# A change to a kernel

A Trainium2 kernel in raw Bass. Each change is traced through the code before it is run; then its result is given, and at the end why.

## The inputs

From the reference program:

~~~python
kernel_name = 'mk_prb_d1_jaxref_r8_9cd6d6'
~~~

The reference program's inputs, by name, type and shape:

~~~text
L0_attn_x: float32 [32, 256, 128]
L0_attn_W_x: float32 [256, 128]
L0_attn_b_x: float32 [256]
L0_attn_W_g: float32 [256, 128]
L0_attn_b_g: float32 [256]
L0_attn_conv_w: float32 [256, 1, 3]
L0_attn_conv_b: float32 [256]
L0_attn_A_raw: float32 [256, 16]
L0_attn_B_ssm: float32 [256, 16]
L0_attn_C_ssm: float32 [256, 16]
L0_attn_W_dt: float32 [256, 128]
L0_attn_b_dt: float32 [256]
L0_attn_W_out: float32 [128, 256]
L0_attn_b_out: float32 [128]
L0_attn_ln_g: float32 [128]
L0_attn_ln_b: float32 [128]
L0_ffn_W1: float32 [8, 128, 512]
L0_ffn_b1: float32 [8, 512]
L0_ffn_W2: float32 [8, 512, 128]
L0_ffn_b2: float32 [8, 128]
~~~

## The kernel

This version passes the check below. Parts that the changes do not touch are left out, as marked.

~~~python
from contextlib import ExitStack
import concourse.bass as bass
from concourse import mybir
ALU = mybir.AluOpType
ACT = mybir.ActivationFunctionType
AX_X = mybir.AxisListType.X
F32 = mybir.dt.float32
F32R = mybir.dt.float32r
BF16 = mybir.dt.bfloat16
I32 = mybir.dt.int32
U32 = mybir.dt.uint32
P = 128
Q = 32
NQ = P // Q
FT = 256
EPS = 1e-5
SOFT = 20.0
DT_MIN, DT_MAX = 0.001, 2.0
def ssm_moe_layer(nc, x, W_x, b_x, W_g, b_g, conv_w, conv_b, A_raw, B_ssm, C_ssm, W_dt, b_dt,
                  W_out, b_out, ln_g, ln_b, W1, b1, W2, b2, out):
    B, L, D = x.shape
    H, S = A_raw.shape
    E, _, DFF = W1.shape
    assert D == P and H % P == 0 and DFF % P == 0 and L % P == 0
    NTOK = B * L
    NT = NTOK // P
    HB = H // P
    KB = DFF // P
    NC = L // Q
    BC = B * NC
    CH = 512
    NCH = NTOK // CH
    TPC = CH // P
    NG = P // NQ
    NPAIR = HB * NG // 2
    PPB = NG // 2
    MAXT = (NTOK + E * (FT - 1)) // FT
    ROWS = (MAXT + 2) * FT
    PIECES = [0, NT // 8, NT // 2, NT]
    QT = len(PIECES) - 1
    NACT = [6, 16, 21]
    XT8 = NT // 8
    GB = 4
    NGATE = B // GB
    FH = FT // P
    NPM = 6
    AVF = 3
    NYP = 8
    with ExitStack() as ctx:
        def sb(name, shape, dt=F32):
            return ctx.enter_context(nc.sbuf_tensor(name, shape, dt))
        def sem(name):
            return ctx.enter_context(nc.semaphore(name))
        xs_dram = nc.dram_tensor("sorted_tokens", [ROWS, D], F32).ap()
        ys_dram = nc.dram_tensor("sorted_outputs", [ROWS, D], F32).ap()
        RA = sb("RA", [P, NTOK])
        RB = sb("RB", [P, HB, NTOK])
        RC = sb("RC", [P, HB, NTOK])
        XN = RA[:, :].rearrange("p (t d) -> p t d", d=D)
        UT = [RA[:, :].rearrange("p (g c) -> p g c", g=NG), RC[:, 0, :].rearrange("p (g c) -> p g c", g=NG)]
        YT = [RC[:, 1, :], RA[:, :]]
        INTRA = RB[:, 0, :].rearrange("p (g m) -> p g m", m=P)
        NGRP = HB * NG
        INJ = RB[:, 1, 0:NGRP * NQ * S].rearrange("p (g m) -> p g m", m=NQ * S)
        READ = RB[:, 1, NGRP * NQ * S:NGRP * NQ * S + NPAIR * P].rearrange("p (r m) -> p r m", m=P)
        RR = sb("RR", [P, 7 * CH], F32R)
        xh = [RR[:, s * CH:(s + 1) * CH] for s in range(2)]
        xl = [RR[:, (2 + s) * CH:(3 + s) * CH] for s in range(2)]
        PW = RR[:, 4 * CH:4 * CH + 2 * 3 * HB * P].rearrange("p (v j m) -> p v j m", v=2, m=P)
        W1h = [RR[:, o * DFF:(o + 1) * DFF] for o in (0, 1, 4)]
        W1l = [RR[:, o * DFF:(o + 1) * DFF] for o in (2, 3, 5)]
        XT = RR[:, 6 * DFF:6 * DFF + 2 * FT]
        XTF = sb("XTF", [P, FT])
        AR = sb("AR", [P, 11 * CH])
        xin = [AR[:, s * CH:(s + 1) * CH].rearrange("p (t d) -> p t d", d=D) for s in range(2)]
        mb = [AR[:, (2 + s) * CH:(3 + s) * CH] for s in range(2)]
        eb = [AR[:, (4 + s) * CH:(5 + s) * CH] for s in range(2)]
        junk = AR[:, 6 * CH:7 * CH]
        W2S = [AR[:, s * DFF:(s + 1) * DFF].rearrange("p (k d) -> p k d", k=KB) for s in range(3)]
        RAWX = sb("RAWX", [P, DFF])
        W1RAW = [AR[:, 3 * CH:4 * CH], AR[:, 9 * CH:10 * CH], AR[:, 10 * CH:11 * CH], RAWX[:, :]]
        def raw_slot(k):
            return k + 1 if k < 2 else 0 if k % 2 == 0 else 3
        def raw_loads(k):
            return sum(raw_slot(j) == raw_slot(k) for j in range(k + 1))
        HID = [AR[:, (4 + 2 * n) * CH:(6 + 2 * n) * CH].rearrange("p (k t) -> p k t", k=KB) for n in range(2)]
        XSIN = AR[:, 8 * CH:8 * CH + FT].rearrange("p (h d) -> p h d", h=FH)
        YSB = AR[:, 8 * CH + FT:9 * CH].rearrange("p (h d) -> p h d", h=FH)
        TG = AR[:, 9 * CH:11 * CH]
        identity = sb("identity", [P, P])
        vrows = sb("vrows", [8 + E * KB, P])
        VC = sb("VC", [P, 8 + E * KB])
# ... lines 93 to 120 left out
        posi = sb("posi", [P, NT], U32)
# ... lines 122 to 131 left out
        FST = [sb(f"FST{k}", [P, 8, 6]) for k in range(2)]
        fs = [[sb(f"fs{n}_{k}", [P, 8]) for n in range(5)] for k in range(3)]
        o = [0]
        def carve(region, n, dt=F32):
            a = region[:, o[0]:o[0] + n]
            o[0] += n
            return a if dt == F32 else a.bitcast(dt)
        RC1 = RC[:, 1, :]
        ZERO = carve(RC1, 10 * D)
        ST = carve(RC1, NT * 6).rearrange("p (t k) -> p t k", k=6)
        lt = [carve(RC1, NT) for _ in range(12)]
        xd = carve(RC1, 2 * NT).rearrange("p (t k) -> p t k", k=2)
        ti = carve(RC1, NT, I32)
        OH = carve(RC1, E * NT // 2, BF16)
        PI = carve(RC1, E * NT)
        PA = carve(RC1, E * NT)
        ONE = carve(RC1, E * NT)
        ULT = carve(RC1, P // 2, BF16)
        ONEB = carve(RC1, P // 2, BF16)
        e9 = carve(RC1, E + 1)
        ts9 = carve(RC1, E + 1)
        e8 = [carve(RC1, E) for _ in range(5)]
        e8i = carve(RC1, E, I32)
        WRAW = carve(RC1, (3 * HB + HB) * D).rearrange("p (j d) -> p j d", d=D)
        NS2 = HB * S * (Q + 1)
        o[0] = 0
        EX = carve(RC1, NS2).rearrange("p (b s j) -> p b s j", b=HB, s=S)
        ER = carve(RC1, HB * S * Q).rearrange("p (b s j) -> p b s j", b=HB, s=S)
        KP = carve(RC1, HB * (2 * Q - 1)).rearrange("p (b j) -> p b j", b=HB)
        TA = carve(RC1, HB * (Q + 1) * Q)
        TB = carve(RC1, HB * (Q + 1) * Q)
        D0 = [AR[:, 0:2 * BC], RAWX[:, :]]
        SX = [AR[:, 2 * (n + 1) * BC:2 * (n + 2) * BC] for n in range(2)]
        NDUO = NPAIR // 2
        DPB = PPB // 2
        TB8 = 8
        NB8 = NT // TB8
        TC = TB8 * D
        def batch(region, k):
            return region[:, k * TC:(k + 1) * TC].rearrange("p (t d) -> p t d", d=D)
        NAR = NB8 // 2
        GA = [batch(AR[:, 3 * CH:], n) for n in range(NAR)] + [batch(RB[:, 0, 0:NTOK // 2], n) for n in range(NB8 - NAR)]
        TH = NTOK // 4
        VV = [batch(RB[:, 1, o4:], k) for o4 in (0, 2 * TH, TH, 3 * TH) for k in range(2)]
        assert NB8 == 8 and NG * P == NTOK // 2 and NG * NQ * S == NTOK // 4 and PPB * P == NTOK // 4
        PS = ctx.enter_context(nc.psum_tensor("PS", [P, 8, 512], F32))
        ps = [PS[:, n, :] for n in range(8)]
        lng_b = lng[:, :].rearrange("p (o d) -> p o d", o=1).broadcast_to([P, TB8, D])
        def vpsum(n, t):
            return ps[(2 * n + t // 4) % 8][:, (t % 4) * D:(t % 4 + 1) * D]
# ... lines 182 to 205 left out
        s_zero = sem("zero_tile_ready")
        s_fill = sem("sorted_tokens_cleared")
        s_oh = sem("one_hot_ready")
        s_rank = sem("ranks_ready")
        s_bnd = sem("group_bounds_ready")
        s_pos = sem("positions_ready")
        s_scat = sem("tokens_scattered")
        s_xin = [sem(f"chunk_copied_{s}") for s in range(2)]
        s_xt = [sem(f"chunk_transposed_{s}") for s in range(2)]
        s_hi = [sem(f"chunk_high_ready_{s}") for s in range(2)]
        s_lo = [sem(f"chunk_low_ready_{s}") for s in range(2)]
        s_pr = [[sem(f"projected_{n}_{hb}") for hb in range(HB)] for n in ("dt", "u", "g")]
        s_min = [sem(f"clamped_ready_{hb}") for hb in range(HB)]
# ... lines 219 to 234 left out
        s_xs = sem("sorted_tile_loaded")
        s_tt = sem("sorted_tile_transposed")
        s_xtr = sem("sorted_tile_in_place")
        s_xlo = sem("sorted_tile_low_ready")
        s_m1 = [sem(f"expert_{n}_hidden") for n in "ab"]
# ... lines 240 to 267 left out
        ZR = 10
        XSR = ROWS // P
        NZ = -(-XSR // ZR)
        YR = (ROWS - NTOK) // P
# ... lines 272 to 282 left out
        NSMALL = len(small)
        def gate_cols(n):
            return slice(n * GB * L, (n + 1) * GB * L)
        def expert_bounds(eng):
            eng.wait_ge(s_bnd, 1)
            return [0] + [eng.value_load(tsi[0:1, e:e + 1], min_val=e, max_val=MAXT) for e in range(1, E + 1)]
        block = ctx.enter_context(nc.Block())
        @block.sync
        def _(sp):
            sp.sem_inc(s_yst, 16)
            for q in range(8):
                sp.dma_start(XN[:, q * XT8:(q + 1) * XT8, :], x_v[:, q * XT8:(q + 1) * XT8, :]).then_inc(s_x[q], 16)
            for dst, src in small:
                sp.dma_start(dst, src, allow_slow_non_contiguous=True).then_inc(s_small, 16)
            sp.wait_ge(s_zero, 1)
            for n in range(NZ):
                w = min(ZR, XSR - n * ZR) * D
                sp.dma_start(xs_z[:, n * ZR * D:n * ZR * D + w], ZERO[:, 0:w]).then_inc(s_fill, 16)
            sp.dma_start(ys_dram[NTOK:ROWS, :].rearrange("(p r) d -> p (r d)", p=P)[:, 0:ZR * D], ZERO).then_inc(s_fill, 16)
# ... lines 302 to 307 left out
            for s in range(2):
                sp.dma_start(xin[s], XN[:, s * TPC:(s + 1) * TPC, :]).then_inc(s_xin[s], 16)
            sp.wait_ge(s_nrm, QT)
            sp.wait_ge(s_nra, QT)
            with sp.Fori(1, NCH // 2) as i:
                for s in range(2):
                    sp.wait_ge(s_xt[s], i)
                    sp.dma_start(xin[s], XN[:, bass.ds((i * 2 + s) * TPC, TPC), :]).then_inc(s_xin[s], 16)
            def load_w1(k):
                sp.dma_start(W1RAW[raw_slot(k)], W1[k % E]).then_inc(s_w1[raw_slot(k)], 16)
            def load_w2(k):
                sp.dma_start(W2S[k % 3], W2[k % E].rearrange("(k p) d -> p k d", p=P)).then_inc(s_w2[k % 3], 16)
                sp.dma_start(b2s[:, k % 3, :], b2[k % E:k % E + 1, :].broadcast_to([P, D])).then_inc(s_w2[k % 3], 16)
            bounds = expert_bounds(sp)
            sp.wait_ge(s_scat, 16 * NT)
            sp.dma_start(XSIN, xs_v[0]).then_inc(s_xs, 16)
            for s in range(2):
                sp.wait_ge(s_xt[s], NCH // 2)
                load_w2(s)
            sp.wait_ge(s_tt, 1)
            sp.dma_start(XSIN, xs_v[1]).then_inc(s_xs, 16)
            for hb in range(HB):
                sp.wait_ge(s_exp[hb], NCH)
                sp.wait_ge(s_dte[hb], NCH)
            load_w1(2)
            load_w1(3)
            load_w2(2)
            for g in range(E):
                if 1 <= g < E - 1:
                    sp.wait_ge(s_m2, bounds[g])
                    load_w2(g + 2)
                if 1 <= g <= E - 3:
                    if g == 1:
                        sp.wait_ge(s_ws, 3)
                    else:
                        sp.wait_ge(s_wps, g - 1)
                    load_w1(g + 3)
                with sp.Fori(bounds[g], bounds[g + 1]) as i:
                    sp.wait_ge(s_tt, i + 2)
                    sp.dma_start(XSIN, xs_v[bass.ds(i + 2, 1)].rearrange("o p h d -> p (o h) d")).then_inc(s_xs, 16)
                    sp.wait_ge(s_yad, i + 1)
                    sp.dma_start(ys_v[bass.ds(i, 1)].rearrange("o p h d -> p (o h) d"), YSB).then_inc(s_yst, 16)
            for n in range(NB8):
                if n % (NB8 // 2) == 0:
                    sp.wait_ge(s_yps, PPB if n == 0 else NPAIR)
                sp.dma_start(VV[n], x_v[:, n * TB8:(n + 1) * TB8, :]).then_inc(s_xr[n], 16)
# ... lines 354 to 359 left out
            sp.wait_ge(s_out, 16 * NB8)
        @block.gpsimd
        def _(pool):
            nc.gpsimd.memset(ZERO, 0.0).then_inc(s_zero, 1)
            nc.gpsimd.iota(jv[:, :], [[1, Q + 1]], base=0, channel_multiplier=0,
                           allow_small_or_imprecise_dtypes=True).then_inc(s_jv, 1)
            nc.gpsimd.iota(jr[:, :], [[-1, Q]], base=Q - 1, channel_multiplier=0,
                           allow_small_or_imprecise_dtypes=True).then_inc(s_jv, 1)
            nc.gpsimd.memset(identity[:, :], 0.0).then_inc(s_const, 1)
            nc.gpsimd.memset(ULT, 1.0).then_inc(s_const, 1)
            nc.gpsimd.memset(cmask[:, :], 1.0).then_inc(s_const, 1)
            pool.wait_ge(s_const, 3)
            nc.gpsimd.affine_select(out=identity[:, :], in_=identity[:, :], compare_op=ALU.not_equal, fill=1.0, base=0,
                                    pattern=[[-1, P]], channel_multiplier=1).then_inc(s_const, 1)
            nc.gpsimd.affine_select(out=ULT, in_=ULT, compare_op=ALU.is_gt, fill=0.0, base=0,
                                    pattern=[[1, P]], channel_multiplier=-1).then_inc(s_const, 1)
            nc.gpsimd.affine_select(out=cmask[:, :].rearrange("p (b c) -> p b c", c=NC),
                                    in_=cmask[:, :].rearrange("p (b c) -> p b c", c=NC), compare_op=ALU.is_gt,
                                    fill=0.0, base=0, pattern=[[0, B], [1, NC]], channel_multiplier=0).then_inc(s_const, 1)
            for q in range(QT):
                pool.wait_ge(s_nmr, q + 1)
                for t in range(PIECES[q], PIECES[q + 1] - NACT[q]):
                    ins = nc.gpsimd.tensor_scalar(XN[:, t, :], XN[:, t, :], mean[:, t:t + 1], rstd[:, t:t + 1],
                                                  ALU.subtract, ALU.mult)
                ins.then_inc(s_nrm, 1)
            pool.wait_ge(s_nrm, QT)
            pool.wait_ge(s_nra, QT)
            pool.wait_ge(s_pos, 1)
            pool.wait_ge(s_fill, 16 * (NZ + 2))
            for t in range(NT):
                nc.gpsimd.indirect_dma_start(out=xs_dram, out_offset=bass.IndirectOffsetOnAxis(ap=posi[:, t:t + 1], axis=0),
                                             in_=XN[:, t, :], in_offset=None).then_inc(s_scat, 16)
            def low_part(i):
                pool.wait_ge(s_xtr, i + 1)
                nc.gpsimd.tensor_tensor(XT[:, FT:2 * FT], XTF[:, :], XT[:, 0:FT].bitcast(F32), ALU.subtract
                                        ).then_inc(s_xlo, 1)
            bounds = expert_bounds(pool)
            low_part(0)
            for g in range(E):
                pool.wait_ge(s_w2[g % 3], 32 * (g // 3 + 1))
                pool.wait_ge(s_w2[(g + 1) % 3], 32 * ((g + 1) // 3 + 1))
                if g >= 1:
                    pool.wait_ge(s_yad, bounds[g])
                nc.gpsimd.tensor_tensor(b2p[:, :], b2s[:, g % 3, :], b2s[:, (g + 1) % 3, :], ALU.add).then_inc(s_b2, 1)
                pool.wait_ge(s_b2, 3 * g + 1)
                nc.gpsimd.tensor_scalar(b2p[:, :], b2p[:, :], 0.5, 0.0, ALU.mult, ALU.add).then_inc(s_b2, 1)
                pool.wait_ge(s_b2, 3 * g + 2)
                pool.wait_ge(s_small, 16 * NSMALL)
                nc.gpsimd.tensor_tensor(b2p[:, :], b2p[:, :], lnb[:, :], ALU.add).then_inc(s_b2, 1)
                pool.wait_ge(s_b2, 3 * g + 3)
                if 1 <= g < E - 1:
                    k = g + 2
                    pool.wait_ge(s_m2, bounds[g])
                    pool.wait_ge(s_w1[raw_slot(k)], 16 * raw_loads(k))
                    nc.gpsimd.tensor_copy(W1h[k % 3], W1RAW[raw_slot(k)]).then_inc(s_wph, 1)
                    pool.wait_ge(s_wph, k - 2)
                    nc.gpsimd.tensor_tensor(W1l[k % 3], W1RAW[raw_slot(k)], W1h[k % 3].bitcast(F32), ALU.subtract
                                            ).then_inc(s_wps, 1)
                with pool.Fori(bounds[g], bounds[g + 1]) as i:
                    low_part(i + 1)
                    pool.wait_ge(s_ysb, i + 2)
                    nc.gpsimd.tensor_tensor(YSB, YSB, b2p[:, :].rearrange("p (o d) -> p o d", o=1).broadcast_to([P, FH, D]),
                                            ALU.add).then_inc(s_yad, 1)
            def gather(n):
                for t in range(TB8):
                    nc.gpsimd.indirect_dma_start(out=GA[n][:, t, :], out_offset=None, in_=ys_dram,
                                                 in_offset=bass.IndirectOffsetOnAxis(
                                                     ap=posi[:, n * TB8 + t:n * TB8 + t + 1], axis=0)).then_inc(s_gat[n], 16)
            def base(n):
                pool.wait_ge(s_gat[n], 16 * TB8)
                pool.wait_ge(s_xr[n], 16)
                nc.gpsimd.tensor_tensor(GA[n], GA[n], VV[n], ALU.add).then_inc(s_base, 1)
            pool.wait_ge(s_yst, bounds[E] * 16 + 16)
            pool.wait_ge(s_m2, bounds[E])
            pool.wait_ge(s_xs, bounds[E] * 16 + 32)
            pool.sem_inc(s_step, 1)
            pool.wait_ge(s_mat, 1)
            for n in range(NAR):
                gather(n)
            pool.wait_ge(s_yps, PPB)
            for n in range(NAR, NB8):
                gather(n)
                if n < NAR + 2:
                    base(2 * (n - NAR))
                    base(2 * (n - NAR) + 1)
            for n in range(NAR, NB8):
                base(n)
            pool.wait_ge(s_base, NB8)
            for n in range(NB8 - 1):
                if n < NPM:
                    pool.wait_ge(s_fn, n + 1)
                    if n >= AVF:
                        pool.wait_ge(s_fp, n - AVF + 1)
                    nc.gpsimd.tensor_tensor(VV[n], VV[n], lng_b, ALU.mult).then_inc(s_fg, 1)
                pool.wait_ge(s_fg, n + 1)
                nc.gpsimd.tensor_tensor(VV[n], VV[n], GA[n], ALU.add).then_inc(s_fo, 1)
        @block.scalar
        def _(act):
# ... lines 458 to 463 left out
            def quarter(q):
                act.wait_ge(s_lnv, q + 1)
                c = slice(PIECES[q], PIECES[q + 1])
                nc.scalar.activation(lt[5][:, c], lt[1][:, c], ACT.Ln, bias=epst).then_inc(s_act, 1)
                act.wait_ge(s_act, q + 1)
                nc.scalar.activation(rstd[:, c], lt[5][:, c], ACT.Exp, scale=-0.5).then_inc(s_lny, 1)
            def normalise(q):
                act.wait_ge(s_nmr, q + 1)
                for t in range(PIECES[q + 1] - NACT[q], PIECES[q + 1]):
                    ins = nc.scalar.activation(XN[:, t, :], XN[:, t, :], ACT.Identity, scale=rstd[:, t:t + 1],
                                               bias=nmr[:, t:t + 1])
                ins.then_inc(s_nra, 1)
# ... lines 476 to 480 left out
            for n in range(3 * HB):
                nc.scalar.activation(PW[:, 0, n, :], ps[n // 4][:, (n % 4) * P:(n % 4 + 1) * P], ACT.Copy).then_inc(s_wh, 1)
            normalise(QT - 1)
            def high(s, i):
                act.wait_ge(s_xt[s], i + 1)
                if not isinstance(i, int) or i:
                    act.wait_ge(s_pr[2][HB - 1], i * 2 + (s - 1))
                nc.scalar.activation(xh[s], ps[s], ACT.Copy).then_inc(s_hi[s], 1)
            def gate_input(c, odd):
                if odd:
                    act.wait_ge(s_pr[1][HB - 1], c + 1)
                    nc.scalar.activation(RB[:, HB - 1, bass.ds(c * CH, CH)], ps[4 + HB - 1], ACT.Identity,
                                         bias=bx[:, HB - 1:HB]).then_inc(s_ue[HB - 1], 1)
                for hb in range(HB):
                    act.wait_ge(s_pr[2][hb], c + 1)
                    nc.scalar.activation(RC[:, hb, bass.ds(c * CH, CH)], ps[6 + hb], ACT.Identity,
                                         bias=bg[:, hb:hb + 1]).then_inc(s_ge[hb], 1)
            def softplus(c, blocks=range(HB)):
                for hb in blocks:
                    act.wait_ge(s_min[hb], c + 1)
                    nc.scalar.activation(eb[hb], mb[hb], ACT.Exp).then_inc(s_exp[hb], 1)
                    act.wait_ge(s_exp[hb], c + 1)
                    nc.scalar.activation(eb[hb], eb[hb], ACT.Ln, bias=1.0, accum_out=acc1[:, hb, bass.ds(c, 1)]
                                         ).then_inc(s_ln[hb], 1)
# ... lines 505 to 510 left out
            act.wait_ge(s_vc, 1)
            bounds = expert_bounds(act)
            act.wait_ge(s_pos, 1)
            act.wait_ge(s_fill, 16 * (NZ + 2))
# ... lines 515 to 523 left out
            high(1, NCH // 2 - 1)
            gate_input(NCH - 3, True)
            softplus(NCH - 2)
            gate_input(NCH - 2, False)
            def high_weights(k):
                act.wait_ge(s_w1[raw_slot(k)], 16)
                nc.scalar.activation(W1h[k], W1RAW[raw_slot(k)], ACT.Copy).then_inc(s_wsh, 1)
            high_weights(0)
            softplus(NCH - 1, [0])
            gate_input(NCH - 1, True)
            high_weights(1)
            softplus(NCH - 1, [1])
            act.wait_ge(s_tt, 1)
            nc.scalar.activation(XTF[:, :], ps[0][:, 0:FT], ACT.Copy)
            nc.scalar.activation(XT[:, 0:FT], ps[0][:, 0:FT], ACT.Copy).then_inc(s_xtr, 1)
            nc.scalar.preload_act_table_set("sigmoid_and_others")
            NPIECE = HB * NGATE
            RCF = RC[:, :, :].rearrange("p b t -> p (b t)")
            def gate_piece(n):
                z = RCF[:, bass.ds(n * (GB * L), GB * L)]
                nc.scalar.activation(z, z, ACT.Sigmoid, scale=-1.0).then_inc(s_sig, 1)
            def place_tile(i):
                act.wait_ge(s_tt, i + 1)
                act.wait_ge(s_xlo, i)
                nc.scalar.activation(XTF[:, :], ps[4][:, 0:FT], ACT.Copy)
                nc.scalar.activation(XT[:, 0:FT], ps[4][:, 0:FT], ACT.Copy).then_inc(s_xtr, 1)
            for hb in range(HB):
                act.wait_ge(s_ge[hb], NCH)
                act.wait_ge(s_dte[hb], NCH)
                act.wait_ge(s_ln[hb], NCH)
            for g in range(E):
                if g == 2:
                    with act.If(bounds[2] < NPIECE):
                        with act.Fori(bounds[2], NPIECE) as n:
                            gate_piece(n)
                    nc.scalar.preload_act_table_set("natural_log_exp_and_others")
                    act.wait_ge(s_earg, 1)
                    nc.scalar.activation(EX, EX, ACT.Exp)
                    nc.scalar.activation(ER, ER, ACT.Exp).then_inc(s_eexp, 1)
                with act.Fori(bounds[g], bounds[g + 1]) as i:
                    for n in range(2):
                        e = (g + n) % E
                        for k in range(KB):
                            if k % 2 == 0:
                                act.wait_ge(s_m1[n], i * KB + (k + 2))
                            nc.scalar.activation(HID[n][:, k, :], ps[2 * n + k // 2][:, (k % 2) * FT:(k % 2 + 1) * FT],
                                                 ACT.Relu, bias=B1C[:, e, k:k + 1]).then_inc(s_re[n], 1)
                    place_tile(i + 1)
                    if g < 2:
                        with act.If(i < NPIECE):
                            gate_piece(nc.s_assert_within(i, 0, NPIECE - 1, skip_runtime_bounds_check_because="the If"))
                    act.wait_ge(s_m2, i + 1)
                    act.wait_ge(s_yst, i * 16 + 16)
                    for h in range(FH):
                        ins = nc.scalar.activation(YSB[:, h, :], ps[5 + h][:, 0:D], ACT.Copy, scale=0.5)
                    ins.then_inc(s_ysb, 1)
            def again(n):
                act.wait_ge(s_base, n + 1)
                for t in range(TB8):
                    ti_ = n * TB8 + t
                    ins = nc.scalar.activation(VV[n][:, t, :], VV[n][:, t, :], ACT.Identity, scale=rstd[:, ti_:ti_ + 1],
                                               bias=nmr[:, ti_:ti_ + 1])
                ins.then_inc(s_xa, 1)
            AHEAD = 4
            def decay(q):
                if q >= 2:
                    act.wait_ge(s_scan, q - 1)
                for k in range(2):
                    r = 2 * q + k
                    nc.scalar.activation(D0[q % 2][:, k * BC:(k + 1) * BC], cmask[:, :], ACT.Identity,
                                         scale=A32[:, r:r + 1]).then_inc(s_d0, 1)
# ... lines 595 to 597 left out
            for r in range(NPAIR):
# ... lines 599 to 602 left out
                nc.scalar.activation(UT[hb][:, 2 * rp:2 * rp + 2, :],
                                     PS[:, 2 + 2 * (r % 3):4 + 2 * (r % 3), 0:BC], ACT.Copy).then_inc(s_yev, 1)
                if r in (NPAIR - 9, NPAIR - 6):
                    again((r - NPAIR + 9) // 3)
            again(2)
            again(3)
            def apply(n):
                f = fs[n % 3]
                act.wait_ge(s_fr, n + 1)
                for t in range(TB8 if n < AVF else TB8 // 2):
                    ins = nc.scalar.activation(VV[n][:, t, :], vpsum(n, t), ACT.Identity,
                                               scale=f[3][:, t:t + 1], bias=f[4][:, t:t + 1])
                ins.then_inc(s_fn, 1)
# ... lines 616 to 627 left out
        def _(dve):
            count = [0]
            def link(ins):
                count[0] += 1
                ins.then_inc(s_dve, 1)
                dve.wait_ge(s_dve, count[0])
            V = nc.vector
# ... lines 635 to 644 left out
            def refine(v, y, a, b_):
                link(V.tensor_tensor(a, y, y, ALU.mult))
                link(V.tensor_tensor(b_, a, v, ALU.mult))
                link(V.tensor_scalar(a, b_, -0.5, 1.5, ALU.mult, ALU.add))
                link(V.tensor_tensor(y, y, a, ALU.mult))
            def variance(st, m, v, t1, t2):
                V.tensor_tensor(m, st[:, :, 1], st[:, :, 4], ALU.add)
                V.tensor_tensor(t1, st[:, :, 1], st[:, :, 4], ALU.subtract)
                link(V.tensor_tensor(v, st[:, :, 2], st[:, :, 5], ALU.add))
                link(V.scalar_tensor_tensor(t2, t1, 0.25, t1, ALU.mult, ALU.mult))
                V.tensor_scalar(m, m, 0.5, None, ALU.mult)
                link(V.scalar_tensor_tensor(t1, v, 1.0 / D, t2, ALU.mult, ALU.add))
            def statistics(q):
# ... lines 658 to 668 left out
                link(V.tensor_scalar(m, m, 0.5, None, ALU.mult))
                V.scalar_tensor_tensor(lt[1][:, c], lt[3][:, c], 1.0 / D, lt[2][:, c], ALU.mult, ALU.add).then_inc(s_lnv, 1)
            def scales(q):
                c = slice(PIECES[q], PIECES[q + 1])
                link(V.tensor_tensor(xd[:, c, :], XN[:, c, 0:2], mean[:, c].rearrange("p (t o) -> p t o", o=1).broadcast_to(
                    [P, PIECES[q + 1] - PIECES[q], 2]), ALU.subtract))
                dve.wait_ge(s_lny, q + 1)
                y, a, b_ = rstd[:, c], lt[7][:, c], lt[8][:, c]
                link(V.tensor_tensor(a, y, y, ALU.mult))
                link(V.scalar_tensor_tensor(b_, lt[1][:, c], EPS, a, ALU.add, ALU.mult))
                link(V.tensor_scalar(a, b_, -0.5, 1.5, ALU.mult, ALU.add))
                link(V.tensor_tensor(y, y, a, ALU.mult))
                V.scalar_tensor_tensor(nmr[:, c], mean[:, c], -1.0, rstd[:, c], ALU.mult, ALU.mult).then_inc(s_nmr, 1)
# ... lines 682 to 705 left out
            def low(s, i):
                dve.wait_ge(s_hi[s], i + 1)
                V.tensor_tensor(xl[s], ps[s], xh[s].bitcast(F32), ALU.subtract).then_inc(s_lo[s], 1)
            dve.wait_ge(s_wh, 3 * HB)
            for n in range(3 * HB):
# ... lines 711 to 727 left out
            link(V.tensor_tensor_scan(ts9[:, 1:E + 1], ONE[:, 0:E], nt, 0.0, ALU.mult, ALU.add))
            V.tensor_copy(tsi[:, :], ts9).then_inc(s_bnd, 1)
            link(V.scalar_tensor_tensor(pad, ts9[:, 0:E], float(FT), e9[:, 0:E], ALU.mult, ALU.subtract))
            PA3 = PA.rearrange("p (e t) -> p e t", e=E)
            link(V.tensor_tensor(PA3, pad.rearrange("p (e o) -> p e o", o=1).broadcast_to([P, E, NT]), PA3, ALU.subtract))
            link(V.tensor_tensor(PA, PA, OH, ALU.mult))
            link(V.tensor_reduce(lt[10], PA.rearrange("p (e t) -> p t e", e=E), AX_X, ALU.add))
            V.tensor_copy(posi[:, :], lt[10]).then_inc(s_pos, 1)
            V.tensor_copy(WoT[:, :, :].rearrange("p b d -> p (b d)"), ps[3][:, 2 * P:4 * P]).then_inc(s_wl, 1)
            dve.wait_ge(s_vt, 1)
# ... lines 738 to 740 left out
            for k in (0, 2):
                V.tensor_scalar(cwn[:, :, k], cw[:, :, k], -1.0, None, ALU.mult)
            V.tensor_scalar(cbn[:, :], cb, -1.0, None, ALU.mult)
            V.tensor_scalar(sv[:, :, :], Araw[:, :, :], SOFT, None, ALU.min).then_inc(s_asp, 1)
            link(V.tensor_scalar(sv2[:, :, :], Araw[:, :, :], SOFT, None, ALU.subtract))
            link(V.tensor_scalar(sv2[:, :, :], sv2[:, :, :], 0.0, None, ALU.max))
            def clamp(c, hb):
                dve.wait_ge(s_pr[0][hb], c + 1)
                if not isinstance(c, int) or c:
                    dve.wait_ge(s_exp[hb], c)
                V.scalar_tensor_tensor(mb[hb], ps[2 + hb], bdt[:, hb:hb + 1], softc.broadcast_to([P, CH]), ALU.add, ALU.min
                                       ).then_inc(s_min[hb], 1)
                dve.wait_ge(s_min[hb], c + 1)
                V.scalar_tensor_tensor(junk, ps[2 + hb], bdt[:, hb:hb + 1], mb[hb], ALU.add, ALU.subtract,
                                       accum_out=acc2[:, hb, bass.ds(c, 1)]).then_inc(s_dte[hb], 1)
            def split_low(k):
                dve.wait_ge(s_wsh, k + 1)
                V.tensor_tensor(W1l[k % 3], W1RAW[raw_slot(k)], W1h[k % 3].bitcast(F32), ALU.subtract).then_inc(s_ws, 1)
            def step(s, i, last=False):
                c = i * 2 + s
                clamp(c, 0)
                if not last:
                    low(1 - s, i + s)
                clamp(c, 1)
                if last:
                    split_low(0)
                for hb in range(HB - s):
                    dve.wait_ge(s_pr[1][hb], c + 1)
                    V.tensor_tensor(RB[:, hb, bass.ds(c * CH, CH)], ps[4 + hb], bx[:, hb:hb + 1].broadcast_to([P, CH]),
                                    ALU.add).then_inc(s_ue[hb], 1)
            step(0, 0)
            step(1, 0)
            with dve.Fori(1, NCH // 2 - 1) as i:
                step(0, i)
                step(1, i)
            step(0, NCH // 2 - 1)
            step(1, NCH // 2 - 1, last=True)
            split_low(1)
            bounds = expert_bounds(dve)
            for hb in range(HB):
                dve.wait_ge(s_dte[hb], NCH)
                dve.wait_ge(s_ln[hb], NCH)
                dve.wait_ge(s_ue[hb], NCH)
            V.tensor_reduce(dtv[:, :, 0], acc1[:, :, :], AX_X, ALU.add)
            link(V.tensor_reduce(dtv[:, :, 1], acc2[:, :, :], AX_X, ALU.add))
            link(V.tensor_tensor(dtv[:, :, 0], dtv[:, :, 0], dtv[:, :, 1], ALU.add))
            link(V.tensor_scalar(dtv[:, :, 0], dtv[:, :, 0], 1.0 / NTOK, DT_MIN, ALU.mult, ALU.max))
            link(V.tensor_scalar(dtv[:, :, 0], dtv[:, :, 0], DT_MAX, None, ALU.min))
            dve.wait_ge(s_asq, 2)
            link(V.tensor_tensor(Aneg[:, :, :], sv[:, :, :], sv2[:, :, :], ALU.add))
            link(V.tensor_scalar(Aneg[:, :, :], Aneg[:, :, :], -1.0, None, ALU.mult))
            for hb in range(HB):
                link(V.tensor_scalar(aval[:, hb, :], Aneg[:, hb, :], dtv[:, hb, 0:1], None, ALU.mult))
            def split_weights(k):
                dve.wait_ge(s_w1[raw_slot(k)], 16 * raw_loads(k))
                V.tensor_copy(W1h[k % 3], W1RAW[raw_slot(k)]).then_inc(s_wsh, 1)
                split_low(k)
            dve.wait_ge(s_ws, 2)
            for hb in range(HB):
                for n in range(NGATE):
                    c = gate_cols(n)
                    u, z = RB[:, hb, c], RC[:, hb, c]
                    u3 = u.rearrange("p (b l) -> p b l", l=L)
                    t3 = TG.rearrange("p (b l) -> p b l", l=L)
                    link(V.tensor_scalar(TG, u, cwn[:, hb, 1:2], cbn[:, hb:hb + 1], ALU.mult, ALU.add))
                    link(V.scalar_tensor_tensor(t3[:, :, 1:L], u3[:, :, 0:L - 1], cwn[:, hb, 0:1], t3[:, :, 1:L],
                                                ALU.mult, ALU.add))
                    link(V.scalar_tensor_tensor(t3[:, :, 0:L - 1], u3[:, :, 1:L], cwn[:, hb, 2:3], t3[:, :, 0:L - 1],
                                                ALU.mult, ALU.add))
                    dve.wait_ge(s_sig, hb * NGATE + n + 1)
                    link(V.tensor_tensor(TG, TG, z, ALU.mult))
                    link(V.tensor_tensor(z, u, TG, ALU.subtract))
                    if hb == 0 and n == 0:
                        dve.wait_ge(s_scat, 16 * NT)
                        dve.wait_ge(s_xin[0], 16 * NCH // 2)
                        dve.wait_ge(s_xin[1], 16 * NCH // 2)
                    w = GB * NC
                    link(V.transpose(UT[hb][:, :, n * w:(n + 1) * w].rearrange("p g c -> p c g"),
                                     z.rearrange("p (c i) -> p c i", i=Q)))
                    if hb == 0 and n == 0:
# ... lines 821 to 834 left out
            link(V.tensor_copy(bop[:, :], bo[:, :]))
            link(V.tensor_tensor(bor[:, :], bo[:, :], bop[:, :], ALU.subtract))
            V.tensor_copy(bop[Q:2 * Q, :], bor[Q:2 * Q, :])
            link(V.tensor_copy(bop[2 * Q:, :], bor[2 * Q:, :]))
            link(V.tensor_tensor(bor[2 * Q:, :], bor[2 * Q:, :], bop[2 * Q:, :], ALU.subtract))
            link(V.tensor_copy(bop[2 * Q:, :], bor[2 * Q:, :]))
            link(V.tensor_reduce(half4[:, :, :], identity[:, :].rearrange("p (q h s) -> p h q s", q=NQ, h=2), AX_X, ALU.add))
# ... lines 842 to 849 left out
            KT = TA[:, 0:HB * Q * S].rearrange("p (b j s) -> p b j s", b=HB, s=S)
# ... lines 851 to 857 left out
            TO = TA[:, 0:HB * Q * Q].rearrange("p (b i j) -> p b i j", b=HB, j=Q)
            TT = TB[:, 0:HB * Q * Q].rearrange("p (b g i) -> p b g i", b=HB, i=Q)
# ... lines 860 to 869 left out
            IE = TA[:, 0:HB * S * Q].rearrange("p (b s j) -> p b s j", b=HB, s=S)
            IT = TB[:, 0:HB * S * Q].rearrange("p (b g s) -> p b g s", b=HB, s=S)
# ... lines 872 to 882 left out
            RD = TA.rearrange("p (b i x) -> p b i x", b=HB, x=Q)
# ... lines 884 to 894 left out
            RT = TB.rearrange("p (r a i) -> p a r i", a=2, i=Q + 1)
# ... lines 896 to 903 left out
            link(V.tensor_tensor(A32[:, :], AP2[:, 0, :], AP2[:, 1, :], ALU.add))
            dve.wait_ge(s_re[0], bounds[E] * KB)
            for n in range(2):
                ins = V.memset(ps[n][:, :].rearrange("p (b c) -> p b c", c=NC)[:, :, 0], 0.0)
            ins.then_inc(s_mat, 1)
            def y_piece(hb, n):
                if n == 0:
                    dve.wait_ge(s_yev, (hb + 1) * PPB)
                w = BC // NYP
                V.transpose(YT[hb][:, n * w * Q:(n + 1) * w * Q].rearrange("p (c i) -> p c i", i=Q),
                            UT[hb][:, :, n * w:(n + 1) * w].rearrange("p g c -> p c g")).then_inc(s_ytr, 1)
            dve.wait_ge(s_m2, bounds[E])
            for q in range(NDUO):
                if q >= 2:
# ... lines 918 to 978 left out
        def _(pe):
            T = nc.tensor
# ... lines 981 to 986 left out
            R = 8 + E * KB
            T.transpose(ps[2][:, 0:R], vrows[:, :], identity[0:R, 0:R]).then_inc(s_vt, 1)
            pe.wait_ge(s_oh, 1)
            T.matmul(ps[6], ULT, OH, start=True, stop=True).then_inc(s_rank, 1)
            T.matmul(ps[7], ONEB, OH, start=True, stop=True).then_inc(s_rank, 1)
            def transpose_tile(i, bank):
                pe.wait_ge(s_xs, i * 16 + 16)
                for h in range(FH):
                    ins = T.transpose(ps[bank][:, h * P:(h + 1) * P], XSIN[:, h, :], identity[:, :])
                ins.then_inc(s_tt, 1)
            def transpose_chunk(s, i):
                pe.wait_ge(s_xin[s], (i + 1) * 16)
                if not isinstance(i, int) or i:
                    pe.wait_ge(s_lo[s], i)
                for t in range(TPC):
                    ins = T.transpose(ps[s][:, t * P:(t + 1) * P], xin[s][:, t, :], identity[:, :])
                ins.then_inc(s_xt[s], 1)
            def project(s, i, parts=range(3)):
                c = i * 2 + s
                pe.wait_ge(s_lo[s], i + 1)
                for j in parts:
                    free = (s_dte, s_ue, s_ge)[j]
                    for hb in range(HB):
                        if not isinstance(c, int) or c:
                            pe.wait_ge(free[hb], c)
                        n, bank = j * HB + hb, ps[2 + 2 * j + hb]
                        T.matmul(bank, PW[:, 0, n, :], xh[s], start=True, stop=False)
                        T.matmul(bank, PW[:, 0, n, :], xl[s], start=False, stop=False)
                        T.matmul(bank, PW[:, 1, n, :], xh[s], start=False, stop=True).then_inc(s_pr[j][hb], 1)
            pe.wait_ge(s_wl, 1)
            transpose_chunk(0, 0)
# ... lines 1018 to 1022 left out
            project(0, 0, [2])
            bounds = expert_bounds(pe)
            transpose_chunk(0, 1)
            project(1, 0)
            with pe.Fori(1, NCH // 2 - 1) as i:
                transpose_chunk(1, i)
                project(0, i)
                transpose_chunk(0, i + 1)
                project(1, i)
            i = NCH // 2 - 1
            transpose_chunk(1, i)
            project(0, i)
            project(1, i)
            transpose_tile(0, 0)
            for hb in range(HB):
                pe.wait_ge(s_dte[hb], NCH)
            for g in range(E):
                if g == 0:
                    pe.wait_ge(s_ws, 1)
                    pe.wait_ge(s_w2[0], 32)
                with pe.Fori(bounds[g], bounds[g + 1]) as i:
                    pe.wait_ge(s_xlo, i + 1)
                    for n in range(2):
                        slot = (g + n) % 3
# ... lines 1047 to 1050 left out
                        for k in range(KB):
                            bank = ps[2 * n + k // 2][:, (k % 2) * FT:(k % 2 + 1) * FT]
                            w = slice(k * P, (k + 1) * P)
                            T.matmul(bank, W1h[slot][:, w], XT[:, 0:FT], start=True, stop=False)
                            T.matmul(bank, W1h[slot][:, w], XT[:, FT:2 * FT], start=False, stop=False)
                            T.matmul(bank, W1l[slot][:, w], XT[:, 0:FT], start=False, stop=True).then_inc(s_m1[n], 1)
                    if g == 0:
                        pe.wait_ge(s_ue[0], NCH)
# ... lines 1059 to 1074 left out
            def inject(q):
                hb, dp = divmod(q, DPB)
                if q >= 2:
                    pe.wait_ge(s_scan, q - 1)
                for k in range(2):
                    for ab in range(2):
                        g = 4 * dp + 2 * k + ab
                        u = UT[hb][:, g, :].rearrange("p (b c) -> p b c", c=NC)[:, :, 0:NC - 1]
                        dst = ps[q % 2][64 * ab:64 * ab + 64, k * BC:(k + 1) * BC].rearrange(
                            "p (b c) -> p b c", c=NC)[:, :, 1:NC]
                        ins = T.matmul(dst, INJ[:, hb * NG + g, :], u, start=True, stop=True)
                ins.then_inc(s_inj, 1)
            def out_bank(r, ab):
                return ps[2 + 2 * (r % 3) + ab][:, 0:BC]
            inject(0)
            for q in range(NDUO):
# ... lines 1091 to 1093 left out
                for k in range(2):
# ... lines 1095 to 1097 left out
                    if r == 1:
                        pe.wait_ge(s_xtr, bounds[E] + 1)
                        pe.wait_ge(s_ysb, bounds[E] + 1)
                    for ab in range(2):
                        g = 4 * dp + 2 * k + ab
# ... lines 1103 to 1112 left out
            for n in range(NT // 4):
                pe.wait_ge(s_ytr, NYP + n * NYP // (NT // 4) + 1)
                pe.wait_ge(s_xa, n // 2 + 1)
                if n >= 8:
# ... lines 1117 to 1127 left out
_INS = ['x', 'W_x', 'b_x', 'W_g', 'b_g', 'conv_w', 'conv_b', 'A_raw', 'B_ssm', 'C_ssm', 'W_dt', 'b_dt', 'W_out', 'b_out',
        'ln_g', 'ln_b']
_INS = ['L0_attn_' + n for n in _INS] + ['L0_ffn_' + n for n in ('W1', 'b1', 'W2', 'b2')]
_OUTS = [((32, 256, 128), 'float32')]
def kernel(**inputs):
# ... lines 1133 to 1138 left out
    for name in _INS:
        a = _np.ascontiguousarray(inputs[name])
        arrays[f"in_{name}_dram"] = a
        args.append(nc.dram_tensor(f"in_{name}_dram", a.shape, _mybir.dt.from_np(a.dtype), kind="ExternalInput").ap())
    for i, (shape, dtype) in enumerate(_OUTS):
        dt = _mybir.dt.from_np(_np.dtype(dtype))
        args.append(nc.dram_tensor(f"out_{i}_dram", shape, dt, kind="ExternalOutput").ap())
# ... lines 1146 to 1150 left out
~~~

## The check

Each version is built for the chip and then run in the instruction-level simulator with its race detector on. The run must end, and the outputs must be finite and agree with the reference within bounds. A version can fail by a data race, a semaphore race, a deadlock, NaN or inf, wrong values, a read of memory that it has not written, or a refusal by the build. The simulator fills memory that was never written with NaN and refuses most reads of bytes that still belong to an earlier tile.

## Change 1, to the kernel above

~~~diff
--- before.py
+++ after.py
@@ -64,12 +64,17 @@
         INJ = RB[:, 1, 0:NGRP * NQ * S].rearrange("p (g m) -> p g m", m=NQ * S)
         READ = RB[:, 1, NGRP * NQ * S:NGRP * NQ * S + NPAIR * P].rearrange("p (r m) -> p r m", m=P)
         RR = sb("RR", [P, 7 * CH], F32R)
+        NSLOT = 4
+        iot = sb("iot", [P, 2 + E])
+        tile1, tile256, e64 = iot[:, 0:1], iot[:, 1:2], iot[:, 2:2 + E]
+        need = sb("need", [P, 1], I32)
+        needr = sb("needr", [1, MAXT + 2], I32)
         xh = [RR[:, s * CH:(s + 1) * CH] for s in range(2)]
         xl = [RR[:, (2 + s) * CH:(3 + s) * CH] for s in range(2)]
         PW = RR[:, 4 * CH:4 * CH + 2 * 3 * HB * P].rearrange("p (v j m) -> p v j m", v=2, m=P)
         W1h = [RR[:, o * DFF:(o + 1) * DFF] for o in (0, 1, 4)]
         W1l = [RR[:, o * DFF:(o + 1) * DFF] for o in (2, 3, 5)]
-        XT = RR[:, 6 * DFF:6 * DFF + 2 * FT]
+        XT = sb("XT", [P, 2 * FT], F32R)
         XTF = sb("XTF", [P, FT])
         AR = sb("AR", [P, 11 * CH])
         xin = [AR[:, s * CH:(s + 1) * CH].rearrange("p (t d) -> p t d", d=D) for s in range(2)]
@@ -209,7 +214,11 @@
         s_rank = sem("ranks_ready")
         s_bnd = sem("group_bounds_ready")
         s_pos = sem("positions_ready")
-        s_scat = sem("tokens_scattered")
+        s_scat = [sem(f"block_scattered_{n}") for n in range(NSLOT)]
+        s_ready = sem("blocks_scattered_in_order")
+        s_iot = sem("tile_numbers_ready")
+        s_need = sem("blocks_needed_ready")
+        s_needr = sem("blocks_needed_in_a_row")
         s_xin = [sem(f"chunk_copied_{s}") for s in range(2)]
         s_xt = [sem(f"chunk_transposed_{s}") for s in range(2)]
         s_hi = [sem(f"chunk_high_ready_{s}") for s in range(2)]
@@ -319,12 +328,18 @@
                 sp.dma_start(W2S[k % 3], W2[k % E].rearrange("(k p) d -> p k d", p=P)).then_inc(s_w2[k % 3], 16)
                 sp.dma_start(b2s[:, k % 3, :], b2[k % E:k % E + 1, :].broadcast_to([P, D])).then_inc(s_w2[k % 3], 16)
             bounds = expert_bounds(sp)
-            sp.wait_ge(s_scat, 16 * NT)
+            sp.wait_ge(s_need, 1)
+            sp.dma_start(needr[:, :], need[0:MAXT + 2, 0:1], allow_slow_non_contiguous=True).then_inc(s_needr, 16)
+            sp.wait_ge(s_needr, 16)
+            def wait_rows(i):
+                sp.wait_ge(s_ready, sp.value_load(needr[0:1, i], min_val=1, max_val=NT))
+            wait_rows(slice(0, 1))
             sp.dma_start(XSIN, xs_v[0]).then_inc(s_xs, 16)
             for s in range(2):
                 sp.wait_ge(s_xt[s], NCH // 2)
                 load_w2(s)
             sp.wait_ge(s_tt, 1)
+            wait_rows(slice(1, 2))
             sp.dma_start(XSIN, xs_v[1]).then_inc(s_xs, 16)
             for hb in range(HB):
                 sp.wait_ge(s_exp[hb], NCH)
@@ -344,6 +359,7 @@
                     load_w1(g + 3)
                 with sp.Fori(bounds[g], bounds[g + 1]) as i:
                     sp.wait_ge(s_tt, i + 2)
+                    wait_rows(bass.ds(i + 2, 1))
                     sp.dma_start(XSIN, xs_v[bass.ds(i + 2, 1)].rearrange("o p h d -> p (o h) d")).then_inc(s_xs, 16)
                     sp.wait_ge(s_yad, i + 1)
                     sp.dma_start(ys_v[bass.ds(i, 1)].rearrange("o p h d -> p (o h) d"), YSB).then_inc(s_yst, 16)
@@ -376,6 +392,9 @@
             nc.gpsimd.affine_select(out=cmask[:, :].rearrange("p (b c) -> p b c", c=NC),
                                     in_=cmask[:, :].rearrange("p (b c) -> p b c", c=NC), compare_op=ALU.is_gt,
                                     fill=0.0, base=0, pattern=[[0, B], [1, NC]], channel_multiplier=0).then_inc(s_const, 1)
+            for dst, pattern, base, step in ((tile1, [[0, 1]], 1, 1), (tile256, [[0, 1]], FT, FT), (e64, [[NT, E]], 0, 0)):
+                nc.gpsimd.iota(dst, pattern, base=base, channel_multiplier=step, allow_small_or_imprecise_dtypes=True
+                               ).then_inc(s_iot, 1)
             for q in range(QT):
                 pool.wait_ge(s_nmr, q + 1)
                 for t in range(PIECES[q], PIECES[q + 1] - NACT[q]):
@@ -386,15 +405,19 @@
             pool.wait_ge(s_nra, QT)
             pool.wait_ge(s_pos, 1)
             pool.wait_ge(s_fill, 16 * (NZ + 2))
-            for t in range(NT):
-                nc.gpsimd.indirect_dma_start(out=xs_dram, out_offset=bass.IndirectOffsetOnAxis(ap=posi[:, t:t + 1], axis=0),
-                                             in_=XN[:, t, :], in_offset=None).then_inc(s_scat, 16)
+            for t in range(NT + NSLOT):
+                if t >= NSLOT:
+                    pool.wait_ge(s_scat[t % NSLOT], 16 * (t // NSLOT))
+                    pool.sem_inc(s_ready, 1)
+                if t < NT:
+                    nc.gpsimd.indirect_dma_start(out=xs_dram, in_=XN[:, t, :], in_offset=None,
+                                                 out_offset=bass.IndirectOffsetOnAxis(ap=posi[:, t:t + 1], axis=0)
+                                                 ).then_inc(s_scat[t % NSLOT], 16)
             def low_part(i):
                 pool.wait_ge(s_xtr, i + 1)
                 nc.gpsimd.tensor_tensor(XT[:, FT:2 * FT], XTF[:, :], XT[:, 0:FT].bitcast(F32), ALU.subtract
                                         ).then_inc(s_xlo, 1)
             bounds = expert_bounds(pool)
-            low_part(0)
             for g in range(E):
                 pool.wait_ge(s_w2[g % 3], 32 * (g // 3 + 1))
                 pool.wait_ge(s_w2[(g + 1) % 3], 32 * ((g + 1) // 3 + 1))
@@ -416,10 +439,10 @@
                     nc.gpsimd.tensor_tensor(W1l[k % 3], W1RAW[raw_slot(k)], W1h[k % 3].bitcast(F32), ALU.subtract
                                             ).then_inc(s_wps, 1)
                 with pool.Fori(bounds[g], bounds[g + 1]) as i:
-                    low_part(i + 1)
                     pool.wait_ge(s_ysb, i + 2)
                     nc.gpsimd.tensor_tensor(YSB, YSB, b2p[:, :].rearrange("p (o d) -> p o d", o=1).broadcast_to([P, FH, D]),
                                             ALU.add).then_inc(s_yad, 1)
+                    low_part(i + 2)
             def gather(n):
                 for t in range(TB8):
                     nc.gpsimd.indirect_dma_start(out=GA[n][:, t, :], out_offset=None, in_=ys_dram,
@@ -529,13 +552,13 @@
                 act.wait_ge(s_w1[raw_slot(k)], 16)
                 nc.scalar.activation(W1h[k], W1RAW[raw_slot(k)], ACT.Copy).then_inc(s_wsh, 1)
             high_weights(0)
+            act.wait_ge(s_tt, 1)
+            nc.scalar.activation(XTF[:, :], ps[0][:, 0:FT], ACT.Copy)
+            nc.scalar.activation(XT[:, 0:FT], ps[0][:, 0:FT], ACT.Copy).then_inc(s_xtr, 1)
             softplus(NCH - 1, [0])
             gate_input(NCH - 1, True)
             high_weights(1)
             softplus(NCH - 1, [1])
-            act.wait_ge(s_tt, 1)
-            nc.scalar.activation(XTF[:, :], ps[0][:, 0:FT], ACT.Copy)
-            nc.scalar.activation(XT[:, 0:FT], ps[0][:, 0:FT], ACT.Copy).then_inc(s_xtr, 1)
             nc.scalar.preload_act_table_set("sigmoid_and_others")
             NPIECE = HB * NGATE
             RCF = RC[:, :, :].rearrange("p b t -> p (b t)")
@@ -577,6 +600,8 @@
                     for h in range(FH):
                         ins = nc.scalar.activation(YSB[:, h, :], ps[5 + h][:, 0:D], ACT.Copy, scale=0.5)
                     ins.then_inc(s_ysb, 1)
+            act.wait_ge(s_xlo, bounds[E] + 1)
+            act.sem_inc(s_xtr, 1)
             def again(n):
                 act.wait_ge(s_base, n + 1)
                 for t in range(TB8):
@@ -756,18 +781,34 @@
             def split_low(k):
                 dve.wait_ge(s_wsh, k + 1)
                 V.tensor_tensor(W1l[k % 3], W1RAW[raw_slot(k)], W1h[k % 3].bitcast(F32), ALU.subtract).then_inc(s_ws, 1)
+            def low_tile(i):
+                dve.wait_ge(s_xtr, i + 1)
+                V.tensor_tensor(XT[:, FT:2 * FT], XTF[:, :], XT[:, 0:FT].bitcast(F32), ALU.subtract).then_inc(s_xlo, 1)
             def step(s, i, last=False):
                 c = i * 2 + s
                 clamp(c, 0)
                 if not last:
                     low(1 - s, i + s)
-                clamp(c, 1)
                 if last:
                     split_low(0)
+                    low_tile(0)
+                clamp(c, 1)
                 for hb in range(HB - s):
                     dve.wait_ge(s_pr[1][hb], c + 1)
                     V.tensor_tensor(RB[:, hb, bass.ds(c * CH, CH)], ps[4 + hb], bx[:, hb:hb + 1].broadcast_to([P, CH]),
                                     ALU.add).then_inc(s_ue[hb], 1)
+            dve.wait_ge(s_iot, 3)
+            sel, blk = lt[0][:, 0:2 * E].rearrange("p (k e) -> p k e", k=2), lt[3][:, 0:2]
+            V.tensor_scalar(gt, ts9[:, 0:E], tile1, None, ALU.is_lt)
+            link(V.tensor_scalar(qf, pad, -1.0, tile256, ALU.mult, ALU.add))
+            V.scalar_tensor_tensor(gt, ts9[:, 1:E + 1], tile1, gt, ALU.is_ge, ALU.mult)
+            link(V.tensor_tensor(qf, qf, e9[:, 1:E + 1], ALU.min))
+            V.tensor_tensor(sel[:, 0, :], gt, qf, ALU.mult)
+            link(V.tensor_tensor(sel[:, 1, :], gt, e64, ALU.mult))
+            link(V.tensor_reduce(blk, sel, AX_X, ALU.add))
+            link(V.scalar_tensor_tensor(PA, PI, blk[:, 0:1], ONE, ALU.is_lt, ALU.mult, accum_out=cnt[:, 0:1]))
+            link(V.tensor_scalar(cnt[:, 1:2], cnt[:, 0:1], blk[:, 1:2], 1.0, ALU.subtract, ALU.add))
+            V.tensor_scalar(need[:, :], cnt[:, 1:2], 1.0, None, ALU.max).then_inc(s_need, 1)
             step(0, 0)
             step(1, 0)
             with dve.Fori(1, NCH // 2 - 1) as i:
@@ -796,6 +837,7 @@
                 V.tensor_copy(W1h[k % 3], W1RAW[raw_slot(k)]).then_inc(s_wsh, 1)
                 split_low(k)
             dve.wait_ge(s_ws, 2)
+            low_tile(1)
             for hb in range(HB):
                 for n in range(NGATE):
                     c = gate_cols(n)
@@ -811,7 +853,7 @@
                     link(V.tensor_tensor(TG, TG, z, ALU.mult))
                     link(V.tensor_tensor(z, u, TG, ALU.subtract))
                     if hb == 0 and n == 0:
-                        dve.wait_ge(s_scat, 16 * NT)
+                        dve.wait_ge(s_ready, NT)
                         dve.wait_ge(s_xin[0], 16 * NCH // 2)
                         dve.wait_ge(s_xin[1], 16 * NCH // 2)
                     w = GB * NC
@@ -1032,8 +1074,8 @@
             i = NCH // 2 - 1
             transpose_chunk(1, i)
             project(0, i)
+            transpose_tile(0, 0)
             project(1, i)
-            transpose_tile(0, 0)
             for hb in range(HB):
                 pe.wait_ge(s_dte[hb], NCH)
             for g in range(E):
~~~

### Trace

1. The hunks in order.
 - Buffers: new `iot`, `need`, `needr` and a standalone `XT`, no longer inside `RR`.
 - Semaphores: `s_scat` becomes four; `s_ready`, `s_iot`, `s_need`, `s_needr` are new.
 - SP: copies `need` into a row and waits for a loaded count before each `XSIN` load.
 - Pool: three iotas, a scatter with four slots, no `low_part(0)`, and `low_part(i + 2)` after the add.
 - ACT: tile 0 placed earlier; a closing wait and `sem_inc(s_xtr, 1)`.
 - DVE: `low_tile(0)` and `low_tile(1)`, `split_low(0)` before `clamp(c, 1)`, the block-need arithmetic, and a wait on `s_ready`.
 - PE: `transpose_tile(0, 0)` before `project(1, i)`.

2. Sizes. The assertions give NT = 64, NTOK = 8192, NG = 32, S = 16; CH = 512 and DFF = 512. The output shape gives L = 256 and B = 32, so NCH = 16. With E = 8, MAXT = (8192 + 2040) // 256 = 39. `needr` has 41 entries; the largest index is 38 + 2 = 40, inside.

3. Space. Growth is 2048 bytes for `XT` plus about 210. Several allocations are unprinted, so no total can be formed. The operands are ordinary SBUF.

4. Why `XT` moved. `PW` covers `RR` columns 2048 to 3583, and the old `XT` covered 3072 to 3583. Tile 0 is now placed while `project(1, 7)` may still read `PW`. The separate `XT` removes that overlap.

5. Does the early transpose hurt bank 0? `project(0, 7)` waits `s_lo[0]` at 8, so DVE and, through `s_hi`, ACT have finished reading `ps[0]`. `project(1, 7)` writes banks 2 to 7. The next write of `ps[0]` is the first expert matmul, which waits `s_xlo >= 1`, after ACT's copies. Closed.

6. Does moving `split_low(0)` clobber `xl[0]`? `W1l[0]` is columns 1024 to 1535, which is `xl[0]`. It waits `s_wsh >= 1`; ACT reaches `high_weights(0)` after `gate_input(NCH - 2)`, which waited `s_pr[2][hb] >= 15`. That is `project(0, 7)` complete, so its readers are finished.

7. Can the last step deadlock? DVE waits in `low_tile(0)` for `s_xtr` 1. ACT needs `s_tt` 1, PE needs `s_xs` 16, and SP needs `s_need` and `s_ready`. DVE gives `s_need` before `step(0, 0)`, and Pool's scatters need only positions, fill and normalisation. PE then runs `project(1, 7)`, whose free counts of 15 come from work before DVE's and ACT's new waits. `clamp(15, 0)` needs that projection, not the reverse. No cycle.

8. Scatter counts. At t = 4 Pool waits `s_scat[0] >= 16`, makes `s_ready` 1, then reuses slot 0. At t = 36 it waits slot 0 at 144. At t = 67 it waits slot 3 at 256 and `s_ready` becomes 64. Each slot has one DMA in flight, as the Trainium skill asks for DMA semaphores, so no partial count can meet a wait. `dve.wait_ge(s_ready, NT)` protects `RA` as the old total did.

9. Is the needed block right? On partition i, `gt` is one where `ts9[e] < i + 1` and `ts9[e + 1] >= i + 1`, one expert. `pad` is 256·ts9[e] − e9[e], so `qf` is the tile's last compact position, limited by `e9[e + 1]`. If `PI` holds the inclusive running count per column, the count of columns below it minus 64e plus 1 is the block number, from 1 to 64. The lines forming `PI` and naming `gt`, `qf`, `cnt` are left out; the use is consistent. A tile past the end gets 0 − 0 + 1 = 1, and `s_ready >= 1` follows the fill wait.

10. Read-after-write inside that block: `gt` and `qf` are each consumed after a `link`, as are `sel`, `blk`, `cnt`. `tile1` and the others follow `s_iot >= 3`. The regions `lt`, `PI`, `PA` and `ONE` lie in `RC1`, which `gate_input` later overwrites. Only `project(0, 0)` can run before; gate chunk 0 covers columns 0 to 511, inside `ZERO`. Chunk 1 needs `low(1, 0)`, after the block on DVE. Whether `mean` shares `lt[0]` is in unprinted lines.

11. The row copy: `need[0:41, 0:1]` into `needr[:, :]`, 41 words each side, partition in dim 0. SP waits 16 on `s_needr` before loading. The two shapes are [41, 1] and [1, 41]; whether the builder accepts that is not shown by a printed line. The Trainium skill gives no rule against it.

12. Is reading `xs_dram` during scatters a race? A tile's tokens all lie in blocks up to its need, and their completion precedes `s_ready`. Later blocks write other rows. The passing version already had 64 scatters into this tensor unordered among themselves, which fits a comparison by actual rows, though not conclusively for read against write.

13. Low parts. DVE gives `s_xlo` 1 and 2. `place_tile(1)` waits `s_tt` 2 and `s_xlo` 1, giving `s_xtr` 2; `low_tile(1)` follows. `place_tile(2)` waits `s_xlo >= 2`, so Pool's first, `low_part(2)` at `s_xtr` 3, is ordered after both DVE increments. In a middle trip, i = 10, Pool adds to `YSB`, then waits `s_xtr` 13, from ACT's trip 11. That trip needs tile 11, whose low part came from Pool's trip 9, and `s_yst` 192, from the add just done. No cycle.

14. The last trip. With T tiles, ACT's final placement makes `s_xtr` T + 1, and Pool's last `low_part(T + 1)` needs T + 2. ACT waits `s_xlo >= T + 1`, given by Pool's preceding trip, then `sem_inc`. The extra subtraction writes only `XT`, whose last matmul reads preceded ACT's last placement through `s_m1`. Closed.

15. Does DVE's wait for `s_xtr` 2 stall ACT? ACT needs `s_earg` from DVE only at g = 2. 8192 routed tokens make it improbable that experts 0 and 1 are both empty, and `bounds[2]` is loaded with `min_val=e`, so at least 2: trips come before that wait even then. In trip 0, `s_sig` comes from ACT after `place_tile(1)`, so DVE's later wait is met.

16. Weighing: counts, banks and the tail of the handshake all close. The riskiest new access is the load of `xs_v` during later scatters, closed by `wait_rows` with the count of step 9. The residue is a refusal over the row copy or space, or a hidden alias. The forecast is a pass.

Verdict before the run: it passes the check (chance of passing: 77 in 100).

### Result

The version passed the check. It also gave the right result on a Trainium2 chip.

## Why change 1 passed

A near version failed with a semaphore race:

~~~text
SemaphoreRace: Activation (I-2215) increments semaphore 189:sorted_tile_in_place from 38 to 39 and is not ordered after Pool (I-1252)'s wait for it >= 38, which can be met by Activation (I-2204) (incremented it to 38) and also by this update: on hardware the wait may pass after either.
~~~

From that version to this one:

~~~diff
--- before.py
+++ after.py
@@ -601,4 +601,5 @@
                         ins = nc.scalar.activation(YSB[:, h, :], ps[5 + h][:, 0:D], ACT.Copy, scale=0.5)
                     ins.then_inc(s_ysb, 1)
+            act.wait_ge(s_xlo, bounds[E] + 1)
             act.sem_inc(s_xtr, 1)
             def again(n):
~~~

The fragile place is the end of the tile loop. With `low_part(i + 2)`, Pool waits for `s_xtr` one tile further ahead. After T tiles ACT's placements have raised `s_xtr` to T + 1, but Pool's last trip waits for T + 2. The change supplies the missing count with `act.sem_inc(s_xtr, 1)`.

The message's values fit T = 37. ACT's last placement makes `s_xtr` 38, which Pool's trip 35 awaits. The added increment makes it 39, for trip 36. ACT's last `place_tile` waited only for `s_xlo` 37, which shows that Pool had passed its wait for 37, not the one for 38. In the near version the extra increment was ordered neither after Pool's wait for 38 nor, as the message implies, after the update to 38 that this wait counted, so either update could meet it. The message states that on hardware the wait may pass after either.

`act.wait_ge(s_xlo, bounds[E] + 1)` closes this. DVE gives `s_xlo` 1 and 2, and Pool's `low_part(i + 2)` gives i + 3. The value 38 comes only from the instruction behind Pool's wait for `s_xtr` 38, so that wait has passed before ACT increments to 39. There is no cycle, because trip 35 needs only the 38 already given.

The earlier kernel's Pool waits ended at T + 1 and it had no extra increment, so it needed no such line.

The trace in hindsight. The forecast was right. Step 14 came nearest: it counted T + 1 and T + 2 and named the producer of the awaited `s_xlo`. It closed the buffer accesses and did not say that without the wait two increments could meet Pool's wait for T + 1. Step 16 named the `xs_v` load as riskiest, while the near run failed at the tail.



The run settles for these inputs step 11's row copy, step 3's space and step 12's reads during scatters. Steps 9 and 10 rested partly on left-out lines, which form `PI` and place `mean`, `gt`, `qf` and `cnt`. Step 15 called two empty experts improbable; that case is not run.

To carry over. When a consumer's semaphore waits move one iteration ahead and a closing increment fills the last count, check that this increment is ordered after the consumer has passed its wait for the count before it, or after the increments that this wait counted.
